# A change to a kernel

A Trainium2 kernel in raw Bass. Each change is traced through the code before it is run; then its result is given, and at the end why.

## The kernel

This version passes the check below. Parts that the changes do not touch are left out, as marked.

~~~python
from contextlib import ExitStack
import concourse.bass as bass
from concourse import mybir
ALU = mybir.AluOpType
ACT = mybir.ActivationFunctionType
AX = mybir.AxisListType
F32 = mybir.dt.float32
BF16 = mybir.dt.bfloat16
I32 = mybir.dt.int32
U8 = mybir.dt.uint8
P = 128
EPS = 1e-5
SLOPE = 0.2
BIG = 1.0e30
SKIP = 1.0e6
G = 7
class Tally:
    def __init__(self, eng, sem):
        self.eng, self.sem, self.n = eng, sem, 0
    def of(self, ins):
        ins.then_inc(self.sem, 1)
        self.n += 1
        return ins
    def wait(self, n=None):
        self.eng.wait_ge(self.sem, self.n if n is None else n)
    def step(self, ins):
        self.of(ins)
        self.wait()
def graph_layers(nc, x, src, dst, ea, typ, w_node, b_node, w_edge, b_edge, w_msg, b_msg, w_rel, att_q,
                 att_k, bias, out):
    N, D = x.shape
    E = src.shape[0]
    R = w_rel.shape[1]
    TL = -(-E // P)
    NG = TL // G
    EP = P * TL
    QF, LAST = E // P, E % P
    GD = G * D
    HALVES = ((0, 512), (512, GD))
    SL = TL
    SC = SL // 2
    assert SL == 2 * SC
    FULL, REST = E // SL, E % SL
    assert D == P and TL % G == 0 and NG % 2 == 0 and QF == TL - 1 and 0 < LAST < P
    assert FULL == P - 1 and 0 < REST < SL
    BR = 10
    BC = N // P // BR
    BREM = N - BC * BR * P
    assert BREM <= P and (N // P) % BR == 0
    SLOTS = 3
    K_A = 3
    K_H = [K_A + NG, K_A + NG + 1 + 13]
    K_M = [K_H[0] + 1, K_H[1] + 2]
    K_E = [K_H[1], BC + 1]
    END = NG * (R - 1)
    TURN = [0] + [5 * g - 1 - max(0, g - NG + 3) for g in range(1, NG)]
    HA = 8
    N0 = (TURN[HA - 1] + 4, TURN[NG - 1] + 4)
    PIECES = 8
    STORE = [n + 2 * (PIECES - 1) for n in N0]
    SUMS = [STORE[0] + 5 + 4 * g for g in range(HA)]
    for g in range(HA, NG):
        SUMS.append(max(SUMS[-1] + 4, STORE[1] + 5, (g + 1) * (R - 1) + (4 if g < NG - 1 else 2)))
    SPARE = HA - 1
    SPREAD = [max(STORE[g >= HA], (g + 1) * (R - 1)) for g in range(NG - 1)]
    SPREAD.append(max(STORE[1], SUMS[SPARE]) + 1)
    REFILLS = [g for g in range(NG) if g != SPARE] + [SPARE]
    SLOTS_ALL = SUMS[-1] + 10
    CARRIES = ("keys", "turn", "turn", "max", None, "sum", "whole", None)
    GS = G + G % 2
    W = 2 * BR + 2 * GS
    XD, XS = 2 * BR, 2 * BR + GS
    assert BR % 2 == 0
    assert 0 < K_E[1] - K_M[1] < NG and SUMS[HA] > STORE[1] + 2
    x1_table = nc.dram_tensor("x1_table", (EP, D), F32).ap()
    h1_table = nc.dram_tensor("h1_table", (EP, D), F32).ap()
    typ_rows = nc.dram_tensor("typ_rows", (TL, P), U8).ap()
    same_rows = nc.dram_tensor("same_rows", (TL, P), U8).ap()
    alpha_rows = nc.dram_tensor("alpha_rows", (TL, P), F32).ap()
    with ExitStack() as ctx:
        def sb(name, shape, dt=F32):
            return ctx.enter_context(nc.sbuf_tensor(name, shape, dt))
        def sem(name):
            return ctx.enter_context(nc.semaphore(name))
        xs = sb("xs", [P, TL, D])
        ys = sb("ys", [P, TL, D])
        xd = sb("xd", [P, TL, D])
        work = sb("work", [P, 2, GD])
        stage = sb("stage", [P, SLOTS * BR * D])
        opT = sb("opT", [P, 2, GD])
        typB = sb("typB", [P, 2, GD], U8)
        sameB = sb("sameB", [P, 2, GD], U8)
        wr = sb("wr", [P, R, D])
        q8c = sb("q8c", [P, TL, R])
        q8r = sb("q8r", [TL, R, P])
        mixed = sb("mixed", [P, 2, P])
        identS = sb("identS", [P, P + 1 + R])
        carryF = sb("carryF", [TL, TL])
        carryB = sb("carryB", [TL, TL])
        relu_row = sb("relu_row", [P, 2, P])
        turn = sb("turn", [P, P + 1])
        far = sb("far", [1, TL])
        hotE = sb("hot_edges", [P, TL, R], U8)
        wqk = sb("wqk", [P, 2, 2 * R])
        qk = sb("qk", [P, 2, 2])
        bcol = sb("bcol", [P, 8])
        first = sb("first", [P, 2])
        tail = sb("tail", [P, 1])
        skip = sb("skip", [P, 1])
        keep = sb("keep", [TL, 2])
        epsc = sb("epsc", [P, 1])
        srcI = sb("srcI", [P, TL], I32)
        dstG = sb("dstG", [P, TL], I32)
        outI = sb("outI", [P, TL], I32)
        posI = sb("posI", [P, TL], I32)
        src1 = sb("src1", [P, TL])
        rcpC = sb("rcpC", [P, TL])
        same, nxt, pre, suf, gate, rcp, qR, t0, keyed = (sb("r_" + n, [TL, P]) for n in
                                                          ("same", "next", "pre", "suf", "gate", "rcp", "q", "t0", "keyed"))
        lg_a, fm_a, mx_a = (sb("r_" + n, [P, P]) for n in ("lg", "fm", "m"))
        colbf = sb("colbf", [P, 2, 2, SC + 1], BF16)
        st = sb("st", [P, 2, W, 3])
        sd = sb("sd", [P, 2, W])
        rs = sb("rs", [P, 2, W])
        nm = sb("nm", [P, 2, W])
        ps_y = ctx.enter_context(nc.psum_tensor("ps_y", [P, 2, 1024], F32))
        ps_t = ctx.enter_context(nc.psum_tensor("ps_t", [P, 1024], F32))
        ps_k = ctx.enter_context(nc.psum_tensor("ps_k", [P, 512], F32))
        ps_s = ctx.enter_context(nc.psum_tensor("ps_s", [P, 512], F32))
        ident = identS[:, 1:P + 1]
        identW = identS[:, 1:P + 1 + R]
        QW = P + R
        m_node, m_edge = mixed[:, 0, :], mixed[:, 1, :]
        hot = mixed[0:TL].rearrange("p a b -> p (a b)").bitcast(U8).rearrange("p (r e) -> p r e", e=P)
        lg, fm, mx = (a[0:TL, :] for a in (lg_a, fm_a, mx_a))
        lgC, fmC, mxC = (a[:, 0:TL] for a in (lg_a, fm_a, mx_a))
        k8c = opT[:, 1, 0:TL * R].rearrange("p (t r) -> p t r", r=R)
        kcol = opT[:, 1, TL * R:TL * R + TL]
        S0 = 6 * G
        def scr(n, width=1):
            return xd[:, S0 + n:S0 + n + width, :].rearrange("p a b -> p (a b)")
        srcR, typR, dstR, prevR, nextR = (scr(n)[0:TL, :].bitcast(I32) for n in range(5))
        dstS, aboveS, diffS, lowS = (scr(5 + n)[:, 0:SL].bitcast(I32) for n in range(4))
        srcF, dstF, outF = (scr(9 + n)[0:TL, :] for n in range(3))
        w_sm = scr(12, 3).rearrange("p (a b) -> p a b", a=3)
        w_mT = scr(15)
        diags = scr(16, 2)[0:TL, 0:2 * TL]
        spread = scr(18, 2)[0:TL, :]
        typ8, same8 = (scr(21 + n)[0:TL, 0:P // 4].bitcast(U8) for n in range(2))
        ones = scr(55)
# ... lines 151 to 155 left out
        def slot(c):
            b = c % SLOTS
            return stage[:, b * BR * D:(b + 1) * BR * D].rearrange("p (r d) -> p r d", d=D)
        def grp(t, g):
            return t[:, g * G:g * G + G, :]
        def cols_of(t, g):
            return grp(t, g).rearrange("p a b -> p (a b)")
        def grpc(t, g):
            return t[:, g * G:g * G + G]
        def masked(n):
            return work[:, n % 3, :] if n % 3 < 2 else opT[:, 0, :]
        def alpha_home(g):
            return cols_of(xs, SPARE if g == NG - 1 else g)
        def scored(t):
            o = t // 3 * 512 + t % 3 * QW
            return ps_t[:, o:o + QW]
        def scored_last(b):
            o = b * 512 + 3 * QW
            return ps_t[:, o:o + (P // 2, P // 2 + R)[b]]
        def back(t):
            return ps_s[:, t * P:(t + 1) * P] if t < 4 else ps_k[:, (t - 4) * P:(t - 3) * P]
        def wide(ap, n):
            return ap.unsqueeze(2).to_broadcast([ap.shape[0], ap.shape[1], n])
        def mid(ap, n):
            return ap.unsqueeze(1).to_broadcast([ap.shape[0], n, ap.shape[1]])
# ... lines 181 to 230 left out
        BLOCKS = ((0, Q16), (Q16, QF))
        WHOLE = ((0, 112), (112, FULL))
        N_IDX = 4 + 3 + 3 + 3 + 3 + 2
        N_PAR = 15
        block = ctx.enter_context(nc.Block())
        @block.sync
        def _(sp):
            def load_rows(dest, v, s):
                for lo, hi in BLOCKS:
                    sp.dma_start(dest[lo:hi, :], v[lo * P:hi * P].rearrange("(t p) -> t p", p=P)).then_inc(s, 16)
                sp.dma_start(dest[QF:TL, 0:LAST], v[QF * P:E].unsqueeze(0)).then_inc(s, 16)
            def src_spread(g):
                if (g + 1) * GD <= E:
                    sp.dma_start(srcB, src_pad[:, g * GD:(g + 1) * GD].to_broadcast([P, GD])).then_inc(srcB_in, 16)
                    return
                real = E - g * GD
                sp.dma_start(srcB[:, 0:real], src_pad[:, g * GD:E].to_broadcast([P, real])).then_inc(srcB_in, 16)
                sp.dma_start(srcB[:, real:GD], src_pad[:, 0:GD - real].to_broadcast([P, GD - real])).then_inc(srcB_in, 16)
            def same_spread(n):
                g = n % NG
                sp.dma_start(sameB[:, n % 2, :], same_flat[:, g * GD:(g + 1) * GD].to_broadcast([P, GD])).then_inc(sameB_in[n % 2], 16)
            def typ_spread(n):
                g = n % NG
                sp.dma_start(typB[:, n % 2, :], typ_flat[:, g * GD:(g + 1) * GD].to_broadcast([P, GD])).then_inc(typB_in[n % 2], 16)
            def edges(c):
                t0_, t1_ = 2 * c * G, min(2 * (c + 1) * G, QF)
                sp.dma_start(ys[:, t0_:t1_, :], ea[t0_ * P:t1_ * P].rearrange("(t p) d -> p t d", p=P)).then_inc(ea_in[c], 16)
                if t1_ == QF:
                    sp.dma_start(ys[0:LAST, QF, :], ea[QF * P:E]).then_inc(ea_in[c], 16)
                    sp.dma_start(ys[LAST:P, QF, :], ea[0:P - LAST]).then_inc(ea_in[c], 16)
            def bulk_step(k):
                b = (k - 1) % SLOTS
                sp.wait_ge(b_norm2, k)
                sp.dma_start(o_bulk[:, (k - 1) * BR:k * BR, :], slot(b)).then_inc(bulk_out[b], 16)
                if k + SLOTS - 1 > BC:
                    return
                sp.wait_ge(bulk_out[b], 16 * ((k - 1) // SLOTS + 1))
                if k + SLOTS - 1 == BC:
                    sp.dma_start(slot(b)[0:BREM, 0, :], x[BC * BR * P:N]).then_inc(bulk_in[b], 16)
                    return
                c = k + SLOTS - 1
                sp.dma_start(slot(b), x_bulk[:, c * BR:(c + 1) * BR, :]).then_inc(bulk_in[b], 16)
# ... lines 273 to 308 left out
            for g in range(NG + 1):
                if 0 < g < NG - 1:
                    sp.wait_ge(p_step, g + 1)
                    src_spread(g + 1)
                if g % 2 and g // 2 + 2 < NG // 2:
                    edges(g // 2 + 2)
                if g < NG:
# ... lines 316 to 321 left out
                if g == NG - 1:
                    sp.wait_ge(p_ready, 1)
                    sp.dma_start(wr[:], w_rel[0].rearrange("r f g -> f r g")).then_inc(w0_in, 16)
            def alpha_store(j, half):
                sp.wait_ge(s_alpha[j], half + 1)
                if half:
                    for g in range(HA):
                        sp.wait_ge(al_in[g], 16 * (j + 1))
                    sp.dma_start(alpha_rows, lg).then_inc(al_out, 16)
                else:
                    sp.dma_start(alpha_rows[0:HA * G, :], lg[0:HA * G, :]).then_inc(al_out, 16)
                sp.wait_ge(al_out, 16 * (2 * j + half + 1))
            def alpha_spread(j, g):
                if g < NG - 1:
                    sp.wait_ge(m_used[j], (g + 1) * (R - 1))
                else:
                    sp.wait_ge(g_mul[j], SPARE + 1)
                sp.dma_start(alpha_home(g), alpha_flat[:, g * GD:(g + 1) * GD].to_broadcast([P, GD])).then_inc(al_in[g], 16)
            def sums_step(j, g):
                sp.wait_ge(g_scan[j], g + 1)
                n = (1 + j) * NG + g + 2
                if n < 3 * NG:
                    same_spread(n)
            def h1_store(g):
                sp.wait_ge(f_rows[1], g + 1)
                sp.dma_start(grp(h1_rows, g), grp(ys, g)).then_inc(tab_out[1][g % 2], 16)
            for j in range(2):
                for k in range(K_H[j], K_M[j] - 1):
                    bulk_step(k)
                for n in range(SLOTS_ALL):
                    g, r = n // (R - 1), n % (R - 1) + 1
                    if r == 4 and K_M[j] + g <= K_E[j]:
                        bulk_step(K_M[j] + g - 1)
                    if n in STORE:
                        alpha_store(j, STORE.index(n))
                    for s in range(NG):
                        if SPREAD[s] == n:
                            alpha_spread(j, s)
                        if SUMS[s] == n:
                            sums_step(j, s)
                        if j == 0 and SUMS[s] + 4 == n:
                            h1_store(s)
                    if g < NG and r == R - 1:
                        m = j * NG + g + 2
                        if m < 2 * NG:
                            sp.wait_ge(m_mask[j], (g + 1) * (R - 1))
                            typ_spread(m)
                        if j == 1 and K_M[j] + g == K_E[j]:
                            sp.wait_ge(b_norm2, BC + 1)
                            sp.dma_start(out[BC * BR * P:N], slot(BC)[0:BREM, 0, :]).then_inc(bulk_out[BC % SLOTS], 16)
                    if j == 0 and n == END:
                        sp.wait_ge(m_used[0], END)
                        sp.dma_start(wr[:], w_rel[1].rearrange("r f g -> f r g")).then_inc(w1_in, 16)
        @block.gpsimd
        def _(pool):
# ... lines 377 to 391 left out
            def gather(g, buf, table, idx, sems, bound=None, first=None):
                u = g % 2
                if g >= 2:
                    pool.wait_ge(sems[u], 16 * G * (g // 2))
                for t in range(g * G, g * G + G):
                    if first is not None:
                        behind(g, first + t - g * G)
                    extra = {} if bound is None else dict(bounds_check=bound, oob_is_err=False)
                    nc.gpsimd.indirect_dma_start(
                        out=buf[:, t, :], out_offset=None, in_=table,
                        in_offset=bass.IndirectOffsetOnAxis(ap=idx[:, t:t + 1], axis=0), **extra).then_inc(sems[u], 16)
# ... lines 403 to 435 left out
            for g in range(NG):
# ... lines 437 to 443 left out
                elif g == 1:
                    pool.wait_ge(a_ys, 1)
                if g * G + G > S0 and (g - 1) * G + G <= S0:
                    pool.wait_ge(prol_d, 1)
                    pool.wait_ge(flags_out, 32)
# ... lines 449 to 470 left out
        def _(pe):
# ... lines 472 to 491 left out
            def carry_product(mat, rhs, n):
                uses[0] += 1
                pe.wait_ge(cy_in, uses[0])
                pe.matmul(ps_s[0:TL, 0:n], mat[:], rhs, start=True, stop=True).then_inc(cy_ps, 1)
            def carry_turn():
                uses[0] += 1
                pe.wait_ge(cy_in, uses[0])
                pe.transpose(ps_s[:, 0:P], turn[:, 0:P], ident).then_inc(cy_ps, 1)
# ... lines 500 to 504 left out
            def turn_group(buf, g):
                pe.wait_ge(a_Ts, turned[0])
                for t in range(g * G, g * G + G):
                    mm = pe.transpose(ps_t[:, (t - g * G) * P:(t - g * G + 1) * P], buf[:, t, :], ident)
                mm.then_inc(a_T, 1)
                turned[0] += 1
            def query_scores(j, g, ready, n):
                pe.wait_ge(ready, n)
                if g:
                    pe.wait_ge(f_qs[j], g)
                for t in range(G):
                    mm = pe.matmul(ps_k[:, 3 * P + t * R:3 * P + (t + 1) * R], ys[:, g * G + t, :], wqk[:, 0, j * R:(j + 1) * R],
                                   start=True, stop=True)
                mm.then_inc(f_q[j], 1)
            def positions(g):
                pe.wait_ge(p_step, g + 1)
                for t in range(G):
                    o = ps_y[:, 1, t * P:t * P + SC + 1]
                    for u in range(2):
                        for w in range(2):
                            mm = pe.matmul(o, stepT[:, u, t * P:(t + 1) * P], colbf[:, w, u, :],
                                           start=(u == w == 0), stop=(u == w == 1))
                mm.then_inc(p_row, 1)
            def turn_xs(g):
                pe.wait_ge(xs_in[0][g % 2], (g // 2 + 1) * (16 * G))
                turn_group(xs, g)
            def messages(g):
                if g % 2 == 0:
                    pe.wait_ge(ea_in[g // 2], 16 if g < NG - 2 else 48)
                turn_group(ys, g)
                pe.wait_ge(a_Ts, turned[0])
                if g:
                    pe.wait_ge(a_ys, g)
                for lo, hi in HALVES:
                    pe.matmul(ps_y[:, 0, lo:hi], m_node, opT[:, 0, lo:hi], start=True, stop=False)
                    mm = pe.matmul(ps_y[:, 0, lo:hi], m_edge, opT[:, 1, lo:hi], start=False, stop=True)
                mm.then_inc(a_msg, 1)
# ... lines 542 to 544 left out
            def rows_scores(g):
                pe.wait_ge(f_rows[0], g + 1)
                turn_group(xd, g)
                pe.wait_ge(x_used, min(g + 2, NG))
                query_scores(0, g, a_Ts, turned[0])
# ... lines 550 to 572 left out
                    positions(g + 1)
            uses[0] += 1
            pe.wait_ge(cy_in, uses[0])
            pe.transpose(ps_s[:, 0:TL], rcp[:], identQ).then_inc(cy_ps, 1)
            rows_scores(NG - 1)
            held = [()]
            def ps_t_free(*until):
                for s_, n in held[0]:
                    pe.wait_ge(s_, n)
                held[0] = until
            def layer(j):
                def turn_rows(g):
                    pe.wait_ge(xs_in[j + 1][g % 2], (g // 2 + 1) * (16 * G))
                    ps_t_free((m_Ts[j], g + 1))
                    for t in range(G):
                        mm = pe.transpose(ps_t[:, t * P:(t + 1) * P], xs[:, g * G + t, :], ident)
                    mm.then_inc(m_T[j], 1)
                def back_rows(g):
                    pe.wait_ge(g_act[j], g + 1)
                    if j == 0:
                        ps_t_free((f_rows[1], g + 1), (f_qs[1], g + 1))
                    else:
                        ps_t_free((last_used, g + 1))
                    for t in range(G):
                        row = ys[:, g * G + t, :]
                        if j == 0 and t < G - 1:
                            pe.matmul(scored(t), row, identW, start=True, stop=True)
                        elif j == 0:
                            pe.matmul(scored_last(0), row, identW[:, 0:P // 2], start=True, stop=True)
                            mm = pe.matmul(scored_last(1), row, identW[:, P // 2:QW], start=True, stop=True)
                        else:
                            mm = pe.transpose(ps_t[:, t * P:(t + 1) * P], ys[:, g * G + t, :], ident)
                    mm.then_inc(g_T[j], 1)
                def carry(p):
                    kind = CARRIES[p]
                    if kind == "keys":
                        uses[0] += 1
                        pe.wait_ge(cy_in, uses[0])
                        pe.transpose(ps_s[0:TL, 0:P], kcol, ident).then_inc(cy_ps, 1)
                    elif kind == "turn":
                        carry_turn()
                    elif kind == "max":
                        carry_product(carryB, mx[:, 0:1], 1)
                    elif kind == "sum":
                        carry_product(carryF, fm[:, P - 1:P], 1)
                    elif kind == "whole":
                        carry_product(carryB, rcp[:, 0:1], 1)
                def key_scores(g):
                    pe.wait_ge(m_Ts[j], g + 1)
                    if g:
                        pe.wait_ge(k_c[j], g)
                    for t in range(G):
                        mm = pe.matmul(ps_k[:, t * R:(t + 1) * R], xs[:, g * G + t, :], wqk[:, 1, j * R:(j + 1) * R],
                                       start=True, stop=True)
                    mm.then_inc(k_s[j], 1)
                def product(g, r, n):
                    u = g % 2
                    if r:
                        pe.wait_ge(m_mask[j], n + 1)
                    for lo, hi in HALVES:
                        rows = masked(n)[:, lo:hi] if r else cols_of(xs, g)[:, lo:hi]
                        mm = pe.matmul(ps_y[:, u, lo:hi], wr[:, r, :], rows, start=(r == 0), stop=(r == R - 1))
                    if r:
                        mm.then_inc(m_used[j], 1)
                pe.wait_ge(f_qs[j], NG)
                for r in range(R):
                    mm = pe.transpose(ps_y[0:TL, 1, r * P:(r + 1) * P], q8c[:, :, r], ident)
                mm.then_inc(q_T, 1)
                turn_rows(0)
                pe.wait_ge(w_diff, j + 1)
                for n in range(SLOTS_ALL):
                    g, r = n // (R - 1), n % (R - 1) + 1
                    if n < END:
                        if r == 1:
                            if g == 1:
                                pe.wait_ge(q_used, j + 1)
                                carry_product(carryB, q8r[:, :, 0], R)
                            pe.wait_ge(m_Ts[j], g + 1)
                            if g >= 2:
                                pe.wait_ge(m_ys[j], g - 1)
                            product(g, 0, n)
                        product(g, r, n)
                    for s in range(NG):
                        if TURN[s] + 2 == n:
                            key_scores(s)
                        if s and TURN[s] == n:
                            turn_rows(s)
                        if SUMS[s] + 2 == n:
                            back_rows(s)
                    for half in range(2):
                        if n in range(N0[half], STORE[half], 2):
                            carry((n - N0[half]) // 2)
                    if n == STORE[1] + 1:
                        uses[0] += 1
                        pe.wait_ge(cy_in, uses[0])
                        pe.matmul(ps_s[:, 0:1], ident[0:TL, HA * G - 1:HA * G].to_broadcast([TL, P]), keep[:, 1:2],
                                  start=True, stop=True).then_inc(cy_ps, 1)
            for j in range(2):
                layer(j)
        @block.scalar
        def _(act):
            a = nc.scalar
            def copy(o, i_):
                return a.activation(o, i_, ACT.Copy)
            def out_of_psum(o, i_, producer, n, done):
                act.wait_ge(producer, n)
                copy(o, i_).then_inc(done, 1)
            act.dma_start(w_sm[:, 0, :], w_msg).then_inc(par_in, 16)
            act.dma_start(w_sm[:, 1, :], w_node).then_inc(par_in, 16)
            act.dma_start(w_sm[:, 2, :], w_edge).then_inc(par_in, 16)
            act.dma_start(bcol[:, 0:1], b_node.unsqueeze(1)).then_inc(par_in, 16)
            act.dma_start(bcol[:, 1:2], b_edge.unsqueeze(1)).then_inc(par_in, 16)
            act.dma_start(bcol[:, 3:4], b_msg.unsqueeze(1)).then_inc(par_in, 16)
            for j in range(2):
                act.dma_start(bcol[:, 5 + j:6 + j], bias[j].unsqueeze(1)).then_inc(par_in, 16)
                act.dma_start(relu_row[:, j, :], bias[j:j + 1, :].to_broadcast([P, D])).then_inc(par_in, 16)
                act.dma_start(qk[:, j, 0:1], att_q[j]).then_inc(par_in, 16)
                act.dma_start(qk[:, j, 1:2], att_k[j]).then_inc(par_in, 16)
            act.dma_start(w_all, w_rel.rearrange("l r f g -> f (l r) g")).then_inc(par_in, 16)
            act.wait_ge(wmT_p, 1)
            copy(w_mT, ps_t[:, 0:P]).then_inc(wmT_s, 1)
            act.wait_ge(wrT_p, 1)
            copy(wT[:, 0:R, :], ps_y[:, 0, :].rearrange("p (a b) -> p a b", b=P))
            copy(wT[:, R:2 * R, :], ps_y[:, 1, :].rearrange("p (a b) -> p a b", b=P)).then_inc(wrT_s, 1)
            act.wait_ge(mix_p, 1)
            copy(m_node, ps_t[:, P:2 * P]).then_inc(mix_s, 1)
            copy(m_edge, ps_t[:, 2 * P:3 * P]).then_inc(mix_s, 1)
            def root(k, lo, hi):
                h = k % 2
                return a.activation(sd[:, h, lo:hi], st[:, h, lo:hi, 2], ACT.Sqrt, bias=epsc[:, 0:1], scale=1.0 / D)
            def bulk_norm(k, half, rows=range(BR)):
                h, c, done = k % 2, k - half, (b_norm1, b_norm2)[half]
                for r in rows:
                    n = half * BR + r
                    ins = a.activation(slot(c)[:, r, :], slot(c)[:, r, :], ACT.Identity,
                                       bias=nm[:, h, n:n + 1], scale=rs[:, h, n:n + 1])
                if rows[-1] == BR - 1:
                    ins.then_inc(done, 1)
            def bulk_step(k, first=True, second=True):
                act.wait_ge(b_sum, k + 1)
                root(k, 0 if first else BR, 2 * BR if second else BR).then_inc(b_sd, 1)
                act.wait_ge(b_rs, k + 1)
                if first:
                    bulk_norm(k, 0)
                if second:
                    bulk_norm(k, 1)
            def norm_rows(buf, g, h, o, done, each=False):
                for t in range(G):
                    ins = a.activation(buf[:, g * G + t, :], buf[:, g * G + t, :], ACT.Identity,
                                       bias=nm[:, h, o + t:o + t + 1], scale=rs[:, h, o + t:o + t + 1])
                    if each or t == G - 1:
                        ins.then_inc(done, 1)
            def query_scores_out(j, g):
                out_of_psum(grp(q8c, g), ps_k[:, 3 * P:3 * P + G * R].rearrange("p (t r) -> p t r", r=R), f_q[j], g + 1, f_qs[j])
            turned = [0]
            def turned_out(o):
                turned[0] += 1
                out_of_psum(o, ps_t[:, 0:GD], a_T, turned[0], a_Ts)
            def messages_out(g):
                act.wait_ge(a_msg, g + 1)
                a.activation(cols_of(ys, g), ps_y[:, 0, 0:GD], ACT.Identity, bias=bcol[:, 4:5]).then_inc(a_ys, 1)
            act.wait_ge(wqk_p, 1)
            act.wait_ge(consts, 6)
            copy(identS[:, P + 1:P + 1 + R], ps_k[:, 2 * R:4 * R].rearrange("p (a c) -> p c a", c=2)[:, 0, :])
            copy(wqk[:], ps_k[:, 0:4 * R].rearrange("p (a c) -> p c a", c=2)).then_inc(wqk_s, 1)
            act.wait_ge(c_r, 1)
            turned_out(opT[:, 0, :])
            act.wait_ge(b_sum, 1)
            root(0, 0, BR).then_inc(b_sd, 1)
            turned_out(opT[:, 1, :])
            act.wait_ge(b_rs, 1)
            bulk_norm(0, 0)
            messages_out(0)
            for k in range(1, K_A):
                bulk_step(k)
            for g in range(NG + 1):
                k = K_A + g - 1
                h = k % 2
                if g:
                    act.wait_ge(b_rs, k + 1)
                if g == NG:
                    norm_rows(xd, g - 1, h, XD, f_rows[0])
                if g:
                    bulk_norm(k, 0, range(BR // 2))
                if g > 1:
                    query_scores_out(0, g - 2)
                if g < NG - 1:
                    act.wait_ge(a_msg, g + 1)
                    turned_out(opT[:, 0, :])
                if g:
                    bulk_norm(k, 0, range(BR // 2, BR))
                if g < NG - 1:
                    turned_out(opT[:, 1, :])
                if 0 < g < NG:
                    norm_rows(xd, g - 1, h, XD, f_rows[0])
                if g:
                    bulk_norm(k, 1, range(BR // 2))
                if g < NG - 1:
                    messages_out(g + 1)
                if g:
                    turned_out(cols_of(ys, g - 1))
                    bulk_norm(k, 1, range(BR // 2, BR))
                    norm_rows(xs, g - 1, h, XS, a_norm)
                if g < NG:
                    act.wait_ge(b_sum, k + 2)
                    root(k + 1, 0, W).then_inc(b_sd, 1)
            query_scores_out(0, NG - 1)
            for j in range(2):
                def rows_T(g):
                    out_of_psum(cols_of(xs, g), ps_t[:, 0:GD], m_T[j], g + 1, m_Ts[j])
                def keys_out(g):
                    out_of_psum(grp(k8c, g), ps_k[:, 0:G * R].rearrange("p (t r) -> p t r", r=R), k_s[j], g + 1, k_c[j])
                def products_out(g):
                    out_of_psum(cols_of(ys, g), ps_y[:, g % 2, 0:GD], m_used[j], (g + 1) * (R - 1), m_ys[j])
                for k in range(K_H[j], K_M[j] - 1):
                    bulk_step(k)
                def relu_sums(g):
                    act.wait_ge(g_scan[j], g + 1)
                    a.activation(cols_of(ys, g), cols_of(ys, g), ACT.Relu, bias=bcol[:, 5 + j:6 + j]).then_inc(g_act[j], 1)
                def fill(g):
                    copy(grp(xs, g), mid(relu_row[:, 0, :], G)).then_inc(refill, 1)
                def h1_out(g):
                    act.wait_ge(g_T[0], g + 1)
                    rows, six = ys[:, g * G:g * G + G - 1, :], slice(g * G, g * G + G - 1)
                    banks = ps_t[:].rearrange("p (b c) -> p b c", b=2)
                    both = banks[:, :, 0:3 * QW].rearrange("p b (t c) -> p b t c", c=QW)
                    copy(rows.rearrange("p (b t) d -> p b t d", b=2), both[:, :, :, 0:P])
                    copy(ys[:, g * G + G - 1, :].rearrange("p (b d) -> p b d", b=2),
                         banks[:, :, 3 * QW:3 * QW + P // 2]).then_inc(f_rows[1], 1)
                    copy(q8c[:, six, :].rearrange("p (b t) r -> p b t r", b=2), both[:, :, :, P:QW])
                    copy(q8c[:, g * G + G - 1, :], scored_last(1)[:, P // 2:]).then_inc(f_qs[1], 1)
                def last_norm(g):
                    act.wait_ge(f_sum, g + 1)
                    root(g, XD, XD + G).then_inc(f_sd, 1)
                    act.wait_ge(f_rs, g + 1)
                    norm_rows(xd, g, g % 2, XD, f_rows[2], each=g == NG - 1)
                k = K_M[j] - 1
                act.wait_ge(b_sum, k + 1)
                root(k, 0, 2 * BR).then_inc(b_sd, 1)
                rows_T(0)
                act.wait_ge(b_rs, k + 1)
                bulk_norm(k, 0, range(BR // 2))
                for n in range(SLOTS_ALL):
                    g, r = n // (R - 1), n % (R - 1) + 1
                    k = K_M[j] + g
                    if n == 0:
                        bulk_norm(k - 1, 0, range(BR // 2, BR))
                    if k <= K_E[j] and r in (2, 3):
                        bulk_norm(k - 1, 1, range((r - 2) * BR // 2, (r - 1) * BR // 2))
                    if k < K_E[j] and r == 4:
                        act.wait_ge(b_sum, k + 1)
                        root(k, 0, 2 * BR).then_inc(b_sd, 1)
                    if k < K_E[j] and r in (6, 7):
                        if r == 6:
                            act.wait_ge(b_rs, k + 1)
                        bulk_norm(k, 0, range((r - 6) * BR // 2, (r - 5) * BR // 2))
                    for s in range(NG):
                        if TURN[s] + 2 == n:
                            keys_out(s)
                        if s and TURN[s] == n:
                            rows_T(s)
                        if SUMS[s] == n:
                            relu_sums(s)
                        if j == 0 and SUMS[s] + 3 == n:
                            h1_out(s)
                            if s not in (SPARE, NG - 1):
                                fill(s)
                        if j == 1 and SUMS[s] + 6 == n:
                            last_norm(s)
                    for half in range(2):
                        if n == N0[half] + 8:
                            act.wait_ge(s_arg[j], half + 1)
                            ins = a.activation(lg, lg, ACT.Exp)
                            if half:
                                ins = a.activation(keep[:, 0:1], keep[:, 0:1], ACT.Exp)
                            ins.then_inc(s_exp[j], 1)
                    if j == 1 and r == R - 1 and k == K_E[j]:
                        bulk_step(BC + 1, first=False)
                    if n < END and r == R - 1:
                        products_out(g)
                if j == 0:
                    fill(NG - 1)
                    act.wait_ge(g_mul[0], NG)
                    fill(SPARE)
        @block.vector
        def _(dve):
            v = nc.vector
            T = Tally(dve, pro)
            STT, TT, TS = v.scalar_tensor_tensor, v.tensor_tensor, v.tensor_scalar
            scan = v.tensor_tensor_scan
            dve.wait_ge(src_in, 64)
            T.step(v.tensor_copy(srcF, srcR))
            dve.sem_inc(src_f, 1)
            dve.wait_ge(idx_in, 16 * N_IDX)
            T.of(v.tensor_copy(dstF, dstR))
            T.of(TT(same[:], dstR, prevR, ALU.is_equal))
            T.of(TT(nxt[:], dstR, nextR, ALU.is_equal))
            T.of(v.tensor_copy(first[:], dstS[:, 0:SL:SC]))
            T.of(TT(diffS[:, 0:SC], dstS[:, 0:SC], aboveS[:, SC:SL], ALU.subtract))
            T.of(TT(diffS[:, SC:SL], dstS[:, SC:SL], dstS[:, 0:SC], ALU.subtract))
            T.step(v.tensor_copy(typ8, typR))
            T.of(v.tensor_copy(same8, same[:]))
            T.step(STT(outF, nxt[:], SKIP, dstF, ALU.mult, ALU.add))
            dve.sem_inc(flags_f, 1)
            dve.sem_inc(dst_f, 1)
            dve.wait_ge(src_T, 1)
            T.of(v.tensor_copy(srcI[:], ps_s[:, 0:TL]))
            T.step(TS(src1[:], ps_s[:, 0:TL], 1.0, None, ALU.add))
            dve.sem_inc(src_r, 1)
            T.of(scan(pre[:], same[:], same[:], 1.0, ALU.mult, ALU.min))
            T.of(scan(suf[:, ::-1], nxt[:, ::-1], nxt[:, ::-1], 1.0, ALU.mult, ALU.min))
            dve.wait_ge(dst_T, 1)
            T.of(TS(dstG[:], ps_t[:, 512:512 + TL], float(N - 1), None, ALU.min))
            T.step(v.tensor_copy(outI[:], ps_t[:, 512 + P:512 + P + TL]))
            dve.sem_inc(dst_r, 1)
            T.of(TS(lowS, diffS, 255, None, ALU.bitwise_and))
            T.step(v.memset(colbf[:, 0, :, SC:SC + 1], 1.0))
            T.of(v.memset(colbf[:, 1, :, SC:SC + 1], 0.0))
            runs = lowS.rearrange("p (u c) -> p u c", c=SC)
            T.of(TT(colbf[:, 0, :, 0:SC], diffS.rearrange("p (u c) -> p u c", c=SC), runs, ALU.subtract))
            T.of(v.tensor_copy(colbf[:, 1, :, 0:SC], runs))
            dve.wait_ge(consts, 6)
            T.of(TS(diags[:, 0:TL], ident[0:TL, 0:TL], pre[:, P - 1:P], None, ALU.mult))
            T.step(TS(diags[:, TL:2 * TL], ident[0:TL, 0:TL], suf[:, 0:1], None, ALU.mult))
            dve.sem_inc(diag_r, 1)
            def spread_steps(g):
                dve.wait_ge(srcB_in, 16 * (g + 1 if g < NG - 1 else g + 2))
                T.of(TS(stepT[:, 0, :], srcB, first[:, 0:1], None, ALU.is_ge))
                T.wait()
                TS(stepT[:, 1, :], srcB, first[:, 1:2], None, ALU.is_ge).then_inc(p_step, 1)
            spread_steps(0)
            T.of(TS(gate[:], same[:], 1.0, BIG, ALU.subtract, ALU.mult))
            T.of(scan(t0[:], same[:], ones[0:TL, :], 0.0, ALU.mult, ALU.add))
            dve.wait_ge(diag_p, 1)
            T.of(v.memset(spread[:, 0:1], 0.0))
            T.of(v.memset(spread[:, 2 * TL + 1:2 * TL + 2], 0.0))
            T.of(v.tensor_copy(spread[:, 1:2 * TL + 1], ps_k[0:TL, P:P + 2 * TL]))
            T.step(TS(far[0:1, :], ps_k[0:1, P:P + TL], 1.0, BIG, ALU.subtract, ALU.mult))
            T.of(scan(carryF[:], spread[:, 0:TL], identS[0:TL, 0:TL], 0.0, ALU.mult, ALU.add))
            T.step(scan(carryB[:, ::-1], spread[:, TL + 2:2 * TL + 2][:, ::-1], identS[0:TL, 2:TL + 2][:, ::-1],
                        0.0, ALU.mult, ALU.add))
            uses = [0]
            def hand_over():
                uses[0] += 1
                dve.sem_inc(cy_in, 1)
            def take():
                dve.wait_ge(cy_ps, uses[0])
            def carried():
                hand_over()
                take()
            dve.wait_ge(par_in, 16 * N_PAR)
            T.of(TT(bcol[:, 2:3], bcol[:, 0:1], bcol[:, 1:2], ALU.add))
            T.step(TS(relu_row[:], relu_row[:], 0.0, None, ALU.max))
            dve.sem_inc(bsum_r, 1)
            carried()
            T.step(STT(t0[:], pre[:], ps_s[0:TL, 0:1], t0[:], ALU.mult, ALU.add))
            T.step(v.reciprocal(rcp[:], t0[:]))
            dve.sem_inc(deg_r, 1)
            dve.wait_ge(mix_s, 2)
            T.step(TT(bcol[:, 4:5], ps_t[:, 3 * P:3 * P + 1], bcol[:, 3:4], ALU.add))
            dve.sem_inc(c_r, 1)
            dve.wait_ge(deg_T, 1)
            T.of(v.tensor_copy(rcpC[:], ps_s[:, 3 * P:3 * P + TL]))
            T.step(v.tensor_copy(rcp[:], typR))
            dve.sem_inc(prol_d, 1)
            def scales(k, lo, hi):
                dev, mean, r_, n_ = sd[:, k % 2, lo:hi], st[:, k % 2, lo:hi, 1], rs[:, k % 2, lo:hi], nm[:, k % 2, lo:hi]
                T.step(v.reciprocal(r_, dev))
                return STT(n_, mean, -1.0, r_, ALU.mult, ALU.mult)
            def pair_stats(h, o, rows):
                both = rows.rearrange("p a d -> p d a")
                return v.bn_stats(st[:, h, o:o + 2, :].rearrange("p a c -> p (a c)"), both)
            def single_stats(h, o, row):
                twice = row.unsqueeze(2).to_broadcast([P, D, 2])
                return v.bn_stats(st[:, h, o:o + 2, :].rearrange("p a c -> p (a c)"), twice)
            def bulk_first(k, pairs=range(BR // 2)):
                dve.wait_ge(bulk_in[k % SLOTS], 16 * (k // SLOTS + 1))
                for r in pairs:
                    T.of(pair_stats(k % 2, 2 * r, slot(k)[:, 2 * r:2 * r + 2, :]))
            def bulk_shift(k):
                dve.wait_ge(b_norm1, k)
                T.of(TT(slot(k - 1), slot(k - 1), mid(relu_row[:, 1, :], BR), ALU.add))
            def bulk_second(k, pairs=range(BR // 2)):
                for r in pairs:
                    if r == 0:
                        T.wait()
                    T.of(pair_stats(k % 2, BR + 2 * r, slot(k - 1)[:, 2 * r:2 * r + 2, :]))
            def bulk_sums():
                T.wait()
                dve.sem_inc(b_sum, 1)
            def bulk_scales(k, lo=0, hi=2 * BR):
                dve.wait_ge(b_sd, k + 1)
                scales(k, lo, hi).then_inc(b_rs, 1)
            def bulk_step(k, first=True, second=True):
                if first:
                    bulk_first(k)
                if second:
                    bulk_shift(k)
                    bulk_second(k)
                bulk_sums()
                bulk_scales(k, 0 if first else BR, 2 * BR if second else BR)
            def bulk_piece(n, k):
                if 0 < n < 3:
                    bulk_first(k, range((n - 1) * 3, min(n * 3, BR // 2)))
                elif n == 3:
                    bulk_shift(k)
                elif n == 4:
                    bulk_second(k)
                    bulk_sums()
                elif n == 6:
                    bulk_scales(k)
            def row_stats(buf, g, h, o):
                for t in range(0, G - 1, 2):
                    T.of(pair_stats(h, o + t, buf[:, g * G + t:g * G + t + 2, :]))
                if G % 2:
                    T.of(single_stats(h, o + G - 1, buf[:, g * G + G - 1, :]))
# ... lines 989 to 1002 left out
            def running_sums(g, n, done):
                dve.wait_ge(sameB_in[n % 2], 16 * (n // 2 + 1))
                ins = scan(cols_of(ys, g), sameB[:, n % 2, :], cols_of(ys, g), tail[:, 0:1] if g else 0.0, ALU.mult, ALU.add)
                if g < NG - 1:
                    T.step(ins)
                    ins = v.tensor_copy(tail[:], ys[:, g * G + G - 1, P - 1:P])
                ins.then_inc(done, 1)
# ... lines 1010 to 1045 left out
            for j in range(2):
# ... lines 1047 to 1057 left out
                hand_over()
                for k in range(K_H[j] + 1, K_M[j]):
                    bulk_step(k)
                def own_queries():
                    take()
                    for r in range(R):
                        T.of(STT(q8r[:, r, :], suf[:], ps_s[0:TL, r:r + 1], q8r[:, r, :], ALU.mult, ALU.add))
                    T.wait()
                    T.step(TT(q8r[:], q8r[:], hot[:], ALU.mult))
                    T.step(v.tensor_reduce(qR[:], q8r[:].rearrange("p r e -> p e r"), AX.X, ALU.add))
                def chain(p, half):
                    if p == 0:
                        lo, hi = (HA, NG) if half else (0, HA)
                        own = slice(lo * G, hi * G)
                        if not half:
                            T.of(v.memset(kcol[:, HA * G:TL], 0.0))
                        dve.wait_ge(k_c[j], hi)
# ... lines 1075 to 1077 left out
                    elif p == 1:
                        take()
                        if half:
                            dve.wait_ge(al_out, 16 * (2 * j + 1))
                        T.step(TT(keyed[:], qR[:], ps_s[0:TL, 0:P], ALU.add))
                        T.step(STT(lg, keyed[:], SLOPE, keyed[:], ALU.mult, ALU.max))
                        if not half:
                            dve.wait_ge(skips, 1)
                            T.step(TS(lg, lg, skip[0:TL, 0:1], None, ALU.add))
                        T.step(scan(fm, gate[:], lg, -BIG, ALU.add, ALU.max))
                        T.step(v.tensor_copy(turn[0:TL, 0:1], fm[:, P - 1:P]))
                        hand_over()
                    elif p == 2:
                        take()
                        T.of(scan(turn[0:1, 1:TL + 1], far[0:1, :], ps_s[0:1, 0:TL], -BIG, ALU.add, ALU.max))
                        T.step(v.memset(turn[0:1, 0:1], -BIG))
                        hand_over()
                    elif p == 3:
                        take()
                        T.step(v.tensor_copy(mx[:, 0:1], ps_s[0:TL, 0:1]))
                        T.step(scan(fm, gate[:], lg, mx[:, 0:1], ALU.add, ALU.max))
                        T.step(TT(t0[:], nxt[:], fm, ALU.mult))
                        T.step(TT(t0[:], fm, t0[:], ALU.subtract))
                        T.step(scan(mx[:, ::-1], nxt[:, ::-1], t0[:, ::-1], 0.0, ALU.mult, ALU.add))
                        hand_over()
                    elif p == 4:
                        take()
                        T.step(STT(mx, suf[:], ps_s[0:TL, 0:1], mx, ALU.mult, ALU.add))
                        if half:
                            T.of(TT(keep[:, 0:1], keep[:, 0:1], mx[:, P - 1:P], ALU.subtract))
                        else:
                            T.of(v.tensor_copy(keep[:, 0:1], mx[:, P - 1:P]))
                        T.step(TT(lg, lg, mx, ALU.subtract))
                        dve.sem_inc(s_arg[j], 1)
                    elif p == 5:
                        dve.wait_ge(s_exp[j], half + 1)
                        T.step(scan(fm, same[:], lg, 0.0, ALU.mult, ALU.add))
                        hand_over()
                    elif p == 6:
                        take()
                        T.step(STT(fm, pre[:], ps_s[0:TL, 0:1], fm, ALU.mult, ALU.add))
                        T.step(TT(t0[:], nxt[:], fm, ALU.mult))
                        T.step(TT(t0[:], fm, t0[:], ALU.subtract))
                        T.step(scan(rcp[:, ::-1], nxt[:, ::-1], t0[:, ::-1], 0.0, ALU.mult, ALU.add))
                        hand_over()
                    elif p == 7:
                        take()
                        T.step(STT(rcp[:], suf[:], ps_s[0:TL, 0:1], rcp[:], ALU.mult, ALU.add))
                        T.step(TS(rcp[:], rcp[:], 1e-16, None, ALU.add))
                        if not half:
                            T.step(v.tensor_copy(keep[:, 1:2], rcp[:, P - 1:P]))
                        T.step(v.reciprocal(rcp[:], rcp[:]))
                        T.step(TT(lg, lg, rcp[:], ALU.mult))
                        dve.sem_inc(s_alpha[j], 1)
                def own_part():
                    T.step(TT(keep[:, 1:2], keep[:, 1:2], rcp[:, P - 1:P], ALU.mult))
                    T.step(TT(keep[:, 1:2], keep[:, 1:2], keep[:, 0:1], ALU.mult))
                    hand_over()
                def weighted(g):
                    if g == HA:
                        take()
                        T.step(TT(tail[:], tail[:], ps_s[:, 0:1], ALU.mult))
                    dve.wait_ge(m_ys[j], g + 1)
                    dve.wait_ge(al_in[g], 16 * (j + 1))
                    TT(cols_of(ys, g), alpha_home(g), cols_of(ys, g), ALU.mult).then_inc(g_mul[j], 1)
                    dve.wait_ge(g_mul[j], g + 1)
                    running_sums(g, (1 + j) * NG + g, g_scan[j])
                def last_rows(g):
                    dve.wait_ge(g_T[1], g + 1)
                    T.step(TT(cols_of(xd, g), ps_t[:, 0:GD], cols_of(xd, g), ALU.add))
                    dve.sem_inc(last_used, 1)
                    row_stats(xd, g, g % 2, XD)
                    T.wait()
                    dve.sem_inc(f_sum, 1)
                def last_scales(g):
                    dve.wait_ge(f_sd, g + 1)
                    scales(g, XD, XD + G).then_inc(f_rs, 1)
                for n in range(SLOTS_ALL):
                    g, r = n // (R - 1), n % (R - 1) + 1
                    if n < END:
                        k = K_M[j] + g
                        m = j * NG + g
                        piece = bulk_piece if k < K_E[j] else lambda n, k: None
                        if r == 1:
                            dve.wait_ge(m_Ts[j], g + 1)
                            dve.wait_ge(typB_in[m % 2], 16 * (m // 2 + 1))
                            piece(0, k)
                        if n >= 3:
                            dve.wait_ge(m_used[j], n - 2)
                        STT(masked(n), typB[:, m % 2, :], float(r), cols_of(xs, g),
                            ALU.is_equal, ALU.mult).then_inc(m_mask[j], 1)
                        piece(r, k)
                    for half in range(2):
                        if n in range(N0[half], STORE[half] + 1, 2):
                            chain((n - N0[half]) // 2, half)
                    if n == STORE[1] + 1:
                        own_part()
                    for s in range(NG):
                        if SUMS[s] == n:
                            weighted(s)
                        if j == 1 and SUMS[s] + 6 == n:
                            last_rows(s)
                        if j == 1 and SUMS[s] + 7 == n:
                            last_scales(s)
                    if n == 3 * (R - 1) - 1:
                        own_queries()
                    if j == 1 and n < END and r == R - 1 and K_M[j] + g == K_E[j]:
                        bulk_step(BC + 1, first=False)
_INS = ['x', 'src', 'dst', 'edge_attr_128', 'edge_type_8', 'L0_gnn_W_node', 'L0_gnn_b_node', 'L0_gnn_W_edge',
        'L0_gnn_b_edge', 'L0_gnn_W_msg', 'L0_gnn_b_msg', 'L1_gnn_W', 'L1_gnn_att_q', 'L1_gnn_att_k', 'L1_gnn_bias']
def kernel(**inputs):
    import numpy as np
    import concourse.bacc as bacc
    from concourse.bass_utils import run_bass_kernel_spmd
    nc = bacc.Bacc("TRN2", target_bir_lowering=False, num_devices=1)
    arrays, args = {}, []
    for name in _INS:
        a = np.ascontiguousarray(inputs[name])
        arrays[f"in_{name}"] = a
        args.append(nc.dram_tensor(f"in_{name}", a.shape, mybir.dt.from_np(a.dtype), kind="ExternalInput").ap())
    args.append(nc.dram_tensor("out_0", inputs["x"].shape, F32, kind="ExternalOutput").ap())
    graph_layers(nc, *args)
    r = run_bass_kernel_spmd(nc, [arrays], core_ids=[0])
    return r.results[0]["out_0"]
~~~

## The check

Each version is built for the chip and then run in the instruction-level simulator with its race detector on. The run must end, and the outputs must be finite and agree with the reference within bounds. A version can fail by a data race, a semaphore race, a deadlock, NaN or inf, wrong values, a read of memory that it has not written, or a refusal by the build. The simulator fills memory that was never written with NaN and refuses most reads of bytes that still belong to an earlier tile.

## Change 1, to the kernel above

~~~diff
--- before.py
+++ after.py
@@ -57,7 +57,7 @@
     HA = 8
     N0 = (TURN[HA - 1] + 4, TURN[NG - 1] + 4)
     PIECES = 8
-    STORE = [n + 2 * (PIECES - 1) for n in N0]
+    STORE = [n + PIECES - 1 for n in N0]
     SUMS = [STORE[0] + 5 + 4 * g for g in range(HA)]
     for g in range(HA, NG):
         SUMS.append(max(SUMS[-1] + 4, STORE[1] + 5, (g + 1) * (R - 1) + (4 if g < NG - 1 else 2)))
@@ -660,8 +660,8 @@
                         if SUMS[s] + 2 == n:
                             back_rows(s)
                     for half in range(2):
-                        if n in range(N0[half], STORE[half], 2):
-                            carry((n - N0[half]) // 2)
+                        if N0[half] <= n + 1 < STORE[half]:
+                            carry(n + 1 - N0[half])
                     if n == STORE[1] + 1:
                         uses[0] += 1
                         pe.wait_ge(cy_in, uses[0])
@@ -840,13 +840,13 @@
                         if j == 1 and SUMS[s] + 6 == n:
                             last_norm(s)
                     for half in range(2):
-                        if n == N0[half] + 8:
+                        if n == N0[half] + 4:
                             act.wait_ge(s_arg[j], half + 1)
                             ins = a.activation(lg, lg, ACT.Exp)
                             if half:
                                 ins = a.activation(keep[:, 0:1], keep[:, 0:1], ACT.Exp)
                             ins.then_inc(s_exp[j], 1)
-                    if j == 1 and r == R - 1 and k == K_E[j]:
+                    if j == 1 and r == 3 and k == K_E[j]:
                         bulk_step(BC + 1, first=False)
                     if n < END and r == R - 1:
                         products_out(g)
@@ -1168,8 +1168,8 @@
                             ALU.is_equal, ALU.mult).then_inc(m_mask[j], 1)
                         piece(r, k)
                     for half in range(2):
-                        if n in range(N0[half], STORE[half] + 1, 2):
-                            chain((n - N0[half]) // 2, half)
+                        if N0[half] <= n <= STORE[half]:
+                            chain(n - N0[half], half)
                     if n == STORE[1] + 1:
                         own_part()
                     for s in range(NG):
@@ -1181,7 +1181,7 @@
                             last_scales(s)
                     if n == 3 * (R - 1) - 1:
                         own_queries()
-                    if j == 1 and n < END and r == R - 1 and K_M[j] + g == K_E[j]:
+                    if j == 1 and n < END and r == 3 and K_M[j] + g == K_E[j]:
                         bulk_step(BC + 1, first=False)
 _INS = ['x', 'src', 'dst', 'edge_attr_128', 'edge_type_8', 'L0_gnn_W_node', 'L0_gnn_b_node', 'L0_gnn_W_edge',
         'L0_gnn_b_edge', 'L0_gnn_W_msg', 'L0_gnn_b_msg', 'L1_gnn_W', 'L1_gnn_att_q', 'L1_gnn_att_k', 'L1_gnn_bias']
~~~

### Trace

1. The diff by hunk.
- `STORE = [n + PIECES - 1 for n in N0]`: chain length 14 slots becomes 7. `SUMS`, `SPREAD` and `SLOTS_ALL` follow, and through them `alpha_rows`, `xs`, `ys`, `sameB`, `ps_t`.
- TensorE: `carry(p)` moves from slot N0+2p to N0+p-1 (`ps_s`, `cy_in`, `cy_ps`).
- ScalarE: Exp from N0+8 to N0+4 (`s_arg`, `s_exp`, `lg`, `keep`). The last `bulk_step(BC + 1)` moves from r=7 to r=3.
- VectorE: `chain(p)` from N0+2p to N0+p, and its last `bulk_step` likewise to r=3.

2. Constants. `wT` copies 1024 columns as 8 blocks, so R=8, R-1=7. `scr(55)` needs TL at least 98; with GD=896, `kcol` ends at 9·TL, so TL=98, NG=14, END=98. K_H=[17,31], K_M=[18,33]. N is not printed; the asserts put BC in 33..45. A node count of 50000 gives BC=39, K_E[1]=40, and is assumed below. TURN = 0,4,9,14,19,24,29,34,39,44,49,54,58,62. N0=(38,66). STORE=[45,73]. SUMS=50,54,...,78,82,...,102, SLOTS_ALL=112. SPREAD: groups 0-5 at 45, then 49,56,73,73,77,84,91, and 79 for group 13. The assert `SUMS[HA] > STORE[1] + 2` is 82>75.

3. Does any piece disappear? TensorE tests `n + 1 < STORE`, so p runs 0..6; `CARRIES[7]` is None, so nothing is lost. VectorE's `N0 <= n <= STORE` gives p 0..7. Four and seven are the None entries, so `uses` counts stay paired.

4. Does TensorE's one-slot lead deadlock? At the end of slot 37 it waits `cy_in` for `chain(0)`, which VectorE reaches at 38 after `STT(masked(38))`. That STT waits `m_used` 36, i.e. product 35, already issued. In general TensorE at n waits for VectorE n+1, needing products through n-2. `chain(0)` needs `k_c` 8: `key_scores(7)` and `keys_out(7)` are at 36. `chain(1)` at 39 takes carry 0 from TensorE slot 37. Closed.

5. Exp, first half: ScalarE slot 42 waits `s_arg` from `chain(4)` at VectorE 42; `chain(5)` at 43 waits `s_exp`. ScalarE slot 41 needs product 41 and `key_scores(8)`, both ahead of TensorE's carry 5 at slot 42. Second half: ScalarE 70 first runs `relu_sums(5)`, needing `weighted(5)` at VectorE 70, which follows `chain(4)` and needs no later ScalarE work. `chain(5)` at 71 is then released.

6. `ps_t` in layer 0. `back_rows` falls at 52,56,60,64,... between `turn_rows` at 54,58,62. `ps_t_free` at 54 waits `f_rows[1]` and `f_qs[1]` of `h1_out(0)`, ScalarE slot 53. At 58 and 62 it needs slots 57 and 61. ScalarE at 58 runs `relu_sums(2)` before `rows_T(12)`; that needs only `weighted(2)`. No cycle; each bank refill follows its read.

7. `ps_t` in layer 1 is tighter. `turn_rows(11)` at 54 waits `last_used` 1, posted by `last_rows(0)` at VectorE 56. VectorE reaches 56 with `m_used` 54, product 53, already done; at 56 it also needs `m_Ts` 9 and a type row sent at SP slot 48. So VectorE must cross 54 and 55 without ScalarE passing `rows_T(11)` at 54. Would the last `bulk_step` stop it? It now sits at g=7, r=3, slot 51, where both engines meet before 54. VectorE waits `b_norm1` 40, given by ScalarE at 48, then `b_sd`; ScalarE at 51 first does `keys_out(10)`, whose product 51 has its mask issued before VectorE's `bulk_step`. The meeting completes.

8. Next: `turn_rows(12)` at 58 waits `last_rows(1)` at VectorE 60, needing product 57. `turn_rows(13)` at 62 waits VectorE 64, needing product 61 and, at 63, `m_Ts` 10. `last_norm(s)` at SUMS+6 waits VectorE SUMS+7: slot 56 needs STT(57), product 54. Slot 64 needs STT(65), product 62. All available.

9. Where this meets the second chain: VectorE 66 waits `k_c` 14 from ScalarE 64, after `last_norm(2)`, released at VectorE 65. TensorE 68 waits `last_used` 4 from VectorE 68, which does `chain(2)` first, fed by TensorE 66. `last_norm(3)` at ScalarE 68 needs VectorE 69, `chain(3)`, fed by TensorE 67. At 72, `back_rows(5)` waits `last_rows(4)`, after `chain(6)`, whose input is carry 5 at TensorE 70. At 73 `chain(7)` takes carry 6 from TensorE 71. Closed.

10. Alpha traffic. Store 0 at SP 45, spreads follow its `al_out` wait; `weighted(0)` is at 50. Store 1 at 73 waits `al_in` for groups 0..7, the last sent at 56. `chain(1)` of half 1 waits `al_out` before changing `lg`. Group 13's spread at 79 waits `g_mul` 8, `weighted(7)` at 78, before reusing `xs` group 7. `xs` overwrite waits `m_used`; `key_scores(s)` precedes that product even for s=13 (64 against 97).

11. `ps_s` and `keep`. Own part is handed over at 74 and taken at 82 with `tail` left by `weighted(7)` at 78; nothing writes `ps_s` between. The Exp of `keep` precedes `s_exp`, which `chain(5)` waits on.

12. Bulk semaphores: SP's bulk_step(39) at 52 needs `b_norm2` 39, finished at ScalarE 51 ahead of the 40th; SP at 55 waits 40. Layer 0 pieces: VectorE 51 needs `b_norm1` 25 from ScalarE 48; ScalarE 54 needs `b_rs` from VectorE's piece at 54, ahead of the `ps_t` waits.

13. GpSimd's waits are partly left out; the printed refill order, groups then 13 then 7, is unchanged. The Trainium skill's rule that PSUM is guarded by bank and quadrant is met by the `ps_t_free` and `cy_in` waits. The riskiest new access is `turn_rows(11)` between layer 1's `back_rows`, closed by `last_used` with the last `bulk_step` moved ahead of slot 54. No fault found; a pass is forecast.

Verdict before the run: it passes the check (chance of passing: 84 in 100).

### Result

The version passed the check. It also gave the right result on a Trainium2 chip.

## Why change 1 passed

A near version deadlocked:

~~~text
DeadlockException: Deadlock detected!
simulate(): machine quiescent with 41 timeline(s) still parked — deadlock:
  core 0 I-1928: parked on SemWait { wait: SyncWait { sync_type: semaphore, id: 121, ant_name: Some("bulk_out0"), wait_mode: sem_ge_imm, wait_value: Some(224), wait_reg: None }, receive_overhead_ns: 8 }
  core 0 I-4660: parked on SemWait { wait: SyncWait { sync_type: semaphore, id: 237, ant_name: Some("last_used"), wait_mode: sem_ge_imm, wait_value: Some(1), wait_reg: None }, receive_overhead_ns: 29 }
[cut]
~~~

From that version to this one:

~~~diff
--- before.py
+++ after.py
@@ -847,5 +847,5 @@
                                 ins = a.activation(keep[:, 0:1], keep[:, 0:1], ACT.Exp)
                             ins.then_inc(s_exp[j], 1)
-                    if j == 1 and r == R - 1 and k == K_E[j]:
+                    if j == 1 and r == 3 and k == K_E[j]:
                         bulk_step(BC + 1, first=False)
                     if n < END and r == R - 1:
@@ -1182,5 +1182,5 @@
                     if n == 3 * (R - 1) - 1:
                         own_queries()
-                    if j == 1 and n < END and r == R - 1 and K_M[j] + g == K_E[j]:
+                    if j == 1 and n < END and r == 3 and K_M[j] + g == K_E[j]:
                         bulk_step(BC + 1, first=False)
 _INS = ['x', 'src', 'dst', 'edge_attr_128', 'edge_type_8', 'L0_gnn_W_node', 'L0_gnn_b_node', 'L0_gnn_W_edge',
~~~

Rule, from the code: each engine runs its own stream in order, so a blocking exchange between ScalarE and VectorE must not stand where one of them first needs the other's later work.

The weak place is layer 1, slot 54. `back_rows(0)` now falls at 52 and leaves `(last_used, 1)` for `turn_rows(11)` at 54. `last_rows(0)` posts that at VectorE slot 56, and ScalarE's `rows_T(11)` at 54 waits for that transpose.

The final `bulk_step(BC + 1, first=False)` makes VectorE wait `b_sd` from ScalarE. At `r == R - 1` it sits at slot 55: VectorE stops there, ScalarE stands at 54, TensorE waits `last_used`, and slot 56 is never reached. The message's `last_used` with value 1 fits this wait alone. The `bulk_out0` wait for 224 = 14·16 is likely the closing wait for slot 0's stores, chunks 0, 3, ..., 39 at BC=39; its line is not printed.

`r == 3` puts both sides at slot 51, before `rows_T(11)`, so the exchange finishes. VectorE then reaches 56 needing nothing of TensorE past product 53.

In the kernel before the change, `back_rows(0)` stood at 59, so the first `last_used` wait came at slot 62, after the exchange at 55.

The trace in hindsight. The forecast was right. Step 7 decided it: it found the `last_used` 1 wait at slot 54, asked whether the last `bulk_step` would stop VectorE before 56, and closed it with slot 51. Step 2's BC=39 was an assumption, since N is not printed; `last_used` at value 1 together with 224 on `bulk_out0` supports it, as only g=7 puts the exchange at 55. Step 13 left GpSimd's unprinted waits open; the pass settles them for the simulator, and the correct chip result agrees. No second fault was named.

To carry over. When a schedule is shortened so that a transpose buffer's release wait moves earlier, list every two-way exchange between the engines that the posting engine must pass before it posts that release, and check that each stands before the slot where one of them first blocks on it.
